# A change to a kernel

A Trainium2 kernel in raw Bass. Each change is traced through the code before it is run; then its result is given, and at the end why.

## The inputs

From the reference program:

~~~python
kernel_name = 'mk_adaln_d1_jaxref_r8_98bcf5'
~~~

The reference program's inputs, by name, type and shape:

~~~text
L0_attn_x: float32 [2, 1024, 128]
L0_attn_c_attn_w: float32 [384, 128]
L0_attn_c_attn_b: float32 [384]
L0_attn_q2l_w: float32 [32, 8]
L0_attn_q2l_b: float32 [32]
L0_attn_kv2l_w: float32 [32, 8]
L0_attn_kv2l_b: float32 [32]
L0_attn_l2o_w: float32 [8, 32]
L0_attn_l2o_b: float32 [8]
L0_attn_wqk_w: float32 [32, 32]
L0_attn_wqk_b: float32 [32]
L0_attn_cproj_w: float32 [128, 128]
L0_attn_cproj_b: float32 [128]
L0_ffn_w_router: float32 [128]
L0_ffn_W1: float32 [128, 512]
L0_ffn_b1: float32 [512]
L0_ffn_W2: float32 [512, 128]
L0_ffn_b2: float32 [128]
L0_c: float32 [2, 128]
L0_wmod: float32 [128, 768]
~~~

## The kernel

This version passes the check below. Parts that the changes do not touch are left out, as marked.

~~~python
from contextlib import ExitStack
import numpy as np
import concourse.bass as bass
from concourse import mybir
F32 = mybir.dt.float32
F32R = mybir.dt.float32r
BF16 = mybir.dt.bfloat16
ACT = mybir.ActivationFunctionType
ALU = mybir.AluOpType
AX = mybir.AxisListType
B, T, C = 2, 1024, 128
H, HD, L = 16, 8, 32
F = 512
KEEP = T // 2
G = 4
NG = H // G
NU = B * NG
# ... lines 18 to 24 stand in the diff
EPS = 1e-5
HALVES = [1, 0]
CHUNKS = [(ph, q, k, max(0, 128 * k - 512 * q), 512 - max(0, 128 * k - 512 * q))
          for ph, q in enumerate(HALVES) for k in range(4 * (q + 1))]
NC = len(CHUNKS)
# ... lines 30 to 33 left out
MAXES = [(ph, i, part, j, max(1, min(G, 512 // max_width(i, part))))
         for ph, q in enumerate(HALVES) for part in range(q, -1, -1) for i in range(4 * q, 4 * q + 4)
         for j in range(0, G, max(1, min(G, 512 // max_width(i, part))))]
NM = len(MAXES)
NM_END = [max(m for m in range(NM) if MAXES[m][0] == ph) + 1 for ph in range(2)]
RING = 3
LAG = 2
# ... lines 41 to 59 stand in the diff
AT = {i: n for n, i in enumerate(BLOCKS)}
FIRST_ROPES = [(0, 1), (1, 1), (1, 0), (0, 0)]
PREP = {(0, 0): ("proj", 0), (0, 1): ("proj", 1), (1, 0): ("proj", 2), (1, 1): ("proj", 3), (2, 0): ("wqk", 0),
        (2, 1): ("proj", 4), (3, 0): ("proj", 5), (4, 0): ("wqk", 1), (4, 1): ("proj", 6), (5, 0): ("proj", 7)}
JOBS = {(NC * (u - 2) + c, p): (*work, u) for u in range(2, NU) for (c, p), work in PREP.items()}
ROPE_STEP = {1: (0, 1), 2: (0, 0), 3: (1, 1), 5: (1, 0)}
# ... lines 66 to 72 stand in the diff
def plan():
    def act_cost(g):
        t, c = divmod(g, NC)
        return (G * CHUNKS[c][4] + STEP_COST + COPY_COST * (c in COPY_STEP) + HIGH_COST * (c in KH_STEP and t + 2 < NU) +
                JOB_COST * sum((g, p) in JOBS for p in range(2)) + sum(LATE_COST + SQRT_COST * (x == ("z", 0)) for x in LATE.get((t, c), ())))
    maxes, turns = {}, {}
    for v, (first, last) in MAX_AT.items():
# ... lines 80 to 83 left out
        for g in range(first, last + 1):
            while items and (g == last or at + cost[items[0]] / 2 < total * sum(act[:g - first + 1]) / sum(act)):
# ... lines 86 to 88 left out
                if m + 1 in NM_END:
                    turns.setdefault(g + 1, []).append(("turn", NM_END.index(m + 1), v))
    steps = []
# ... lines 92 to 98 stand in the diff
            order += mine[:share] + [x for x in rest if x]
            mine = mine[share:]
# ... lines 101 to 117 stand in the diff
        def sb(name, shape, dt=F32):
            return ctx.enter_context(nc.sbuf_tensor(name, shape, dt))
        def sem(name):
            return ctx.enter_context(nc.semaphore(name))
        xs = sb("xs", [128, B * NT, C])
        consts = sb("consts", [128, 272])
        ident = consts[:, 0:128]
        bvb = consts[:, 128:256]
        cols = consts[:, 256:272]
        weights = sb("weights", [128, 1024])
        wqk, cpT = weights[:, 0:128], weights[:, 128:256]
        tri = weights[:, 256:384]
# ... lines 130 to 133 left out
        identb = sb("identb", [128, 128], BF16)
        maskb = sb("maskb", [128, 128], BF16)
# ... lines 136 to 140 left out
        bc = sb("bc", [128, 6, B, C])
        modc = sb("modc", [128, 6, B])
        gate = sb("gate", [128, 10, B])
        yb = sb("yb", [128, 4])
# ... lines 145 to 165 left out
        scol = sb("scol", [128, B * NT])
        wsel = sb("wsel", [128, B * NT])
# ... lines 168 to 172 left out
        late, _ = sb("late", [128, 2 * G * T]), sb("late2", [128, 2 * G * T])
# ... lines 174 to 177 left out
        wqkvT, blockd = extra[:, 770:1154], extra[:, 1154:1282]
        diag = extra[:, 1282:2818].rearrange("p (r b c) -> p r b c", r=6, b=B)
        wraw = extra[0:SR, 2818:3330].rearrange("p (k m) -> p k m", k=4)
        m8 = extra[:, 3330:3458]
        first_w = extra[:, 3715:3907].rearrange("p (a m) -> p a m", a=2)
        l2oT, kvrep, kvb = extra[0:L, 3458:3586], extra[0:L, 3586:3714], extra[0:L, 3714:3715]
# ... lines 184 to 186 left out
        yT = extra[:, 0:1024].rearrange("p (s n) -> p s n", s=2)
        z2 = extra[:, 2050:4098].rearrange("p (t c) -> p t c", c=C)
        res = [extra[:, n:n + 512].rearrange("p (t c) -> p t c", c=C) for n in (1024, 4098)]
        h2T, srow = late[:, 0:2048], late[:, 2048:4096]
        eqm = late[:, 5120:6144]
        proc = late[:, 6144:8192].rearrange("p (t c) -> p t c", c=C)
        actT = parts[:].bitcast(F32).rearrange("p k n -> p (k n)").rearrange("p (s f n) -> p s f n", s=2, f=FT)
        before = [rope[:, n // 2, :].bitcast(BF16)[:, T * (n % 2):T * (n % 2) + T] for n in range(4)] + \
                 [tables[:].bitcast(BF16)[:, T * n:T * n + T] for n in range(4)]
# ... lines 196 to 201 stand in the diff
            return (first_ev, proj_count(0, n)) if u == 0 else (proj_ev, proj_count(u, n) - 8)
        def roped(u, a, half):
            if u == 0:
# ... lines 205 to 211 left out
        x_in = [sem(f"x_in{i}") for i in range(QD)]
        mod_in, qkv_in, attn_in, ffn_in, const_in = (sem(n) for n in (
            "mod_in", "qkv_in", "attn_in", "ffn_in", "const_in"))
        memsets = sem("memsets")
        first_ev, first_rope, pool_gates = (sem(n) for n in ("first_ev", "first_rope", "pool_gates"))
        silu_e, silu_done, mod_mm = (sem(n) for n in ("silu_e", "silu_done", "mod_mm"))
        gates_done, gao_done, diag_done, bc_mm, bc_done = (sem(n) for n in (
            "gates_done", "gao_done", "diag_done", "bc_mm", "bc_done"))
        m8_mm, m8_done, yb_mm, yb_done, wo_mm, wo_done = (sem(n) for n in (
            "m8_mm", "m8_done", "yb_mm", "yb_done", "wo_mm", "wo_done"))
        dve_step = sem("dve_step")
        stats, std_done, zn_done, zn_tr, hT_done = (sem(n) for n in (
            "stats", "std_done", "zn_done", "zn_tr", "hT_done"))
        qk_mm, qkH_done, qkL_done, v_mm, v_done = (sem(n) for n in (
            "qk_mm", "qkH_done", "qkL_done", "v_mm", "v_done"))
        wsplit_done, xadd_done, w2g_done = (sem(n) for n in ("wsplit_done", "xadd_done", "w2g_done"))
        q8_out, s8_in = [sem(f"q8_out{b}") for b in range(B)], sem("s8_in")
        proj_mm, proj_ev, rope_done, rope_step = (sem(n) for n in ("proj_mm", "proj_ev", "rope_done", "rope_step"))
        wqk_mm, qH_done, qL_done, kH_done, kL_done = (sem(n) for n in (
            "wqk_mm", "qH_done", "qL_done", "kH_done", "kL_done"))
        keys_in, queries_in = ([sem(f"{name}{h}") for h in range(2)] for name in ("keys_in", "queries_in"))
        q_staged, k_staged = ([sem(f"{name}{h}") for h in range(2)] for name in ("q_staged", "k_staged"))
        row_in, vu_done = [sem(f"row_in{h}") for h in range(2)], sem("vu_done")
        key_ones, first_s8 = sem("key_ones"), [sem(f"first_s8{h}") for h in range(2)]
        first_mm, first_high = sem("first_mm"), sem("first_high")
        max_mm, max_done, nm_step, nm_done, nm_tr, nmT_done = (sem(n) for n in (
            "max_mm", "max_done", "nm_step", "nm_done", "nm_tr", "nmT_done"))
        score_mm, exp_done, sel_done, pv_mm, o_done = (sem(n) for n in (
            "score_mm", "exp_done", "sel_done", "pv_mm", "o_done"))
        o_tr, ynat_done, yT_mm, yT_done, x1_mm, x1_done = (sem(n) for n in (
# ... lines 242 to 249 stand in the diff
        scratch = nc.dram_tensor("q8_scratch", [128, 4, B * T], F32, kind="Internal").ap()
        staged = nc.dram_tensor("operands", [2, 2, 2, SR, G * 512], F32, kind="Internal").ap()
        block = ctx.enter_context(nc.Block())
        CA, SA, CB, SBC, GA, GAO, GB, GBC, GBS, GB2 = range(10)
        ROWS = [GA, GAO, GB, GBC, GBS, GB2]
        BQ, BK, QB, QRB, KB, KRB, WB, LOB, CPB, B2 = range(10)
# ... lines 256 to 258 left out
        def _(sp):
# ... lines 260 to 276 left out
            def stage(u, a, half):
# ... lines 278 to 283 left out
                rows = staged[u % 2, a, half].rearrange("(s l) (j n) -> s (l j) n", s=3, j=G)
# ... lines 285 to 287 left out
            def load_keys(u, half):
                sp.wait_ge(k_staged[half], 32 * (u + 1))
                if u >= 2:
                    sp.wait_ge(score_mm, 2 * (NC * (u - 2) + LAST[HALVES.index(half)] + 1))
                sp.dma_start(stack[u % 2][0:SR, 1, half].bitcast(F32).rearrange("p j n -> p (j n)"),
                             staged[u % 2, 1, half]).then_inc(keys_in[half], 16)
            def load_first_queries(u, half):
                sp.wait_ge(q_staged[half], 32 * (u + 1))
                sp.dma_start(stack[u % 2][0:SR, 0, half].bitcast(F32).rearrange("p j n -> p (j n)"),
                             staged[u % 2, 0, half]).then_inc(queries_in[half], 16)
# ... lines 298 to 314 left out
            for u in range(1, NU):
                for half in HALVES:
# ... lines 317 to 327 stand in the diff
                sp.wait_ge(fin_done, 4 * (k + 1))
                sp.dma_start(od[:, 4 * i:4 * i + 4, :], proc[:, 4 * i:4 * i + 4, :]).then_inc(out_done, 16)
            sp.wait_ge(out_done, 16 * QD)
        @block.scalar
        def _(act):
            act.dma_start(extra[:, 0:770], d["mod"]).then_inc(mod_in, 16)
            act.dma_start(extra[:, 770:1282], d["qkv"]).then_inc(qkv_in, 16)
            act.dma_start(first_w.rearrange("p a m -> p (a m)"), d["first"]).then_inc(qkv_in, 16)
            act.dma_start(wraw, d["wlat"]).then_inc(attn_in, 16)
            act.dma_start(weights[:], d["weights"]).then_inc(attn_in, 16)
            act.dma_start(extra[0:L, 3458:3715], d["vmap"]).then_inc(attn_in, 16)
            act.wait_ge(mod_in, 16)
            nc.scalar.activation(sig[:, 0:B], cT, ACT.Exp, scale=-1.0).then_inc(silu_e, 1)
# ... lines 341 to 348 left out
            def first_rows(half, a):
                act.wait_ge(first_mm, 2 * (1 - half) + (a if half else 1 - a) + 1)
                nc.scalar.activation(s8[:, a, 512 * half:512 * half + 512], ps[0:SR, FIRST_BANK[half][a], :], ACT.Identity,
                                     bias=cols[0:SR, FIRST_BIAS + a:FIRST_BIAS + a + 1]).then_inc(first_high, 1)
# ... lines 353 to 373 left out
                nc.scalar.activation(rope_tile(u, a, half, rot), ps[:, BANK["proj", n, u], :], ACT.Identity,
                                     bias=bias).then_inc(proj_ev, 1)
# ... lines 376 to 382 left out
            def k_high(u, half):
                act.wait_ge(*roped(u, 1, half))
                if u >= 1:
                    act.wait_ge(k_staged[half], 32 * u)
                nc.scalar.copy(parts[:, 2, 512 * half:512 * half + 512],
                               rope_tile(u, 1, half, 0)).then_inc(kH_done, 1)
            def exps(t, c, pair):
                _, q, k, off, w = CHUNKS[c]
# ... lines 391 to 415 left out
            def o_copy(t, ph):
                q = HALVES[ph]
                act.wait_ge(pv_mm, NC * t + LAST[ph] + 1)
                if t >= 1:
                    act.wait_ge(o_tr, 2 * (t - 1) + ph + 1)
                nc.scalar.copy(oc[:, q], O).then_inc(o_done, 1)
            def gelu(k, f):
# ... lines 423 to 431 left out
            def late(kind, k):
# ... lines 433 to 439 left out
                if kind == "yT":
# ... lines 441 to 443 left out
                    nc.scalar.copy(yT[:, s, :], ps[:, LATE_BANK["yT"][k], :]).then_inc(yT_done, 1)
# ... lines 445 to 451 left out
                elif kind == "zT":
                    act.wait_ge(zT_mm, k + 1)
                    act.wait_ge(score_mm, 2 * NC * (NU - 1))
                    nc.scalar.activation(h2T[:, n5], ps[:, LATE_BANK["zT"][k], :], ACT.Identity,
                                         bias=gate[:, SBC, b:b + 1], scale=gate[:, CB, b:b + 1]).then_inc(h2T_done, 1)
                elif kind == "router":
# ... lines 458 to 471 stand in the diff
                nc.scalar.copy(bc[:].rearrange("p r b c -> p (r b c)")[:, 512 * n:512 * n + 512],
                               ps[:, BANK["rows", n, 0], :]).then_inc(bc_done, 1)
# ... lines 474 to 485 left out
            qk_high(1, 0)
            qk_high(1, 1)
# ... lines 488 to 512 stand in the diff
            for t in range(NU):
                for c in range(NC):
# ... lines 515 to 526 stand in the diff
                        elif kind == "wqk":
                            q_high(u, n)
                        elif kind == "turn":
# ... lines 530 to 540 left out
        def _(pool):
            nc.gpsimd.memset(stack[0][SR:SR + 2, 1].bitcast(F32), 1.0).then_inc(key_ones, 1)
            def rotate(u, a, half):
                for rot, table in ((0, cosT), (1, sinT)):
                    pool.wait_ge(*evicted(u, PROJ.index((a, half, rot))))
                    r = rope_tile(u, a, half, rot)
                    nc.gpsimd.tensor_tensor(r, r, table[:, 512 * half:512 * half + 512], ALU.mult).then_inc(rope_step, 1)
                pool.wait_ge(rope_step, 2 * roped(u, a, half)[1])
                plain, rotated = (rope_tile(u, a, half, rot) for rot in range(2))
                nc.gpsimd.tensor_tensor(plain, plain, rotated, ALU.add).then_inc(rope_done, 1)
# ... lines 551 to 576 left out
            def gates():
                steps = [0]
                def then(ins):
                    steps[0] += 1
                    ins.then_inc(pool_gates, 1)
                    pool.wait_ge(pool_gates, steps[0])
# ... lines 583 to 628 left out
        def _(dve):
            chain = [0]
            def then(ins):
                chain[0] += 1
                ins.then_inc(dve_step, 1)
                dve.wait_ge(dve_step, chain[0])
# ... lines 635 to 672 left out
            def qk_low(i, a):
                dve.wait_ge(qkH_done, 2 * AT[i] + a + 1)
                n = slice(512 * i, 512 * i + 512)
                nc.vector.scalar_tensor_tensor(out=q8[:, 2 * a + 1, n], in0=ps[:, QK_BANK[i][a], :],
                                               scalar=cols[:, BQ + a:BQ + a + 1], in1=q8[:, 2 * a, n].bitcast(F32),
                                               op0=ALU.add, op1=ALU.subtract).then_inc(qkL_done, 1)
            def v_copy(i):
                dve.wait_ge(v_mm, AT[i] + 1)
                nc.vector.tensor_tensor(vnat[:, 4 * i:4 * i + 4, :],
                                        ps[:, V_BANK[i], :].rearrange("p (t c) -> p t c", c=C),
                                        bvb.rearrange("p (o c) -> p o c", o=1).to_broadcast([128, 4, C]),
                                        ALU.add).then_inc(v_done, 1)
# ... lines 685 to 691 left out
            nc.vector.tensor_scalar(wqk, wqk, float(L) ** -0.5, None, ALU.mult).then_inc(wsplit_done, 1)
            nc.vector.tensor_scalar(bqk[:], cols[:, WB:WB + 1], float(L) ** -0.5, None,
                                    ALU.mult).then_inc(wsplit_done, 1)
            def first_low(half, a):
                dve.wait_ge(first_high, 2 * (1 - half) + (a if half else 1 - a) + 1)
                low = s8[32:64, a, 512 * half:512 * half + 512]
                nc.vector.scalar_tensor_tensor(out=low, in0=ps[32:64, FIRST_BANK[half][a], :],
                                               scalar=cols[32:64, FIRST_BIAS + a:FIRST_BIAS + a + 1],
                                               in1=low.bitcast(F32), op0=ALU.add,
# ... lines 701 to 713 stand in the diff
                dve.wait_ge(wo_mm, 1)
                dve.wait_ge(bc_done, 3)
                for b in range(B):
                    ins = nc.vector.tensor_tensor(woT[:, b, :], ps[:, BANK["wo", 0, 0], 0:128], bc[:, 0, b, :], ALU.mult)
                ins.then_inc(wo_done, 1)
            def q_low(u, ph):
# ... lines 720 to 722 left out
                nc.vector.scalar_tensor_tensor(out=parts[:, 1, n], in0=ps[:, BANK["wqk", ph, u], :],
                                               scalar=bqk[:, 0:1], in1=parts[:, 0, n].bitcast(F32),
                                               op0=ALU.add, op1=ALU.subtract).then_inc(qL_done, 1)
            def row_max(v, m):
                _, i, part, j, heads = MAXES[m]
# ... lines 728 to 732 left out
            def row_minima(v, ph):
                half, n = HALVES[ph], 2 * v + ph
                dve.wait_ge(max_done, NM * v + NM_END[ph])
# ... lines 736 to 744 left out
            def load_values(v):
                b, g = v // NG, v % NG
                if v >= 2:
                    dve.wait_ge(pv_mm, NC * (v - 1))
# ... lines 749 to 752 left out
            def norm(t, ph):
# ... lines 754 to 758 left out
                t0 = NT * b + 4 * q
                nc.vector.tensor_tensor(
                    ynat[:, t0:t0 + 4, G * HD * g:G * HD * (g + 1)].rearrange("p t (j e) -> p t j e", e=HD),
# ... lines 762 to 794 stand in the diff
            def late(kind, k):
                s = k % 2
                if kind == "compare":
                    compare(k)
                elif kind == "rank":
                    n = slice(NT * k, NT * k + NT)
                    dve.wait_ge(sig_done, k + 1)
# ... lines 802 to 808 stand in the diff
                    i = ORDER[k]
                    dve.wait_ge(x1_mm, k + 1)
# ... lines 811 to 813 left out
                    dve.wait_ge(xadd_done, B)
                    nc.vector.tensor_tensor(xs[:, 4 * i:4 * i + 4, :],
                                            ps[:, LATE_BANK["x1"][k], :].rearrange("p (t c) -> p t c", c=C),
                                            xs[:, 4 * i:4 * i + 4, :], ALU.add).then_inc(x1_done, 1)
                    dve.wait_ge(x1_done, k + 1)
                    norm_stats(i, stats2)
# ... lines 820 to 826 stand in the diff
                                            ps[:, LATE_BANK["f2"][k], :].rearrange("p (t c) -> p t c", c=C),
                                            bc[:, 5, i // 2:i // 2 + 1, :].to_broadcast([128, 4, C]),
# ... lines 829 to 841 stand in the diff
            def rotate_first(a, half):
                for rot, table in ((0, cosT), (1, sinT)):
                    i = PROJ.index((a, half, rot))
                    dve.wait_ge(proj_mm, proj_count(0, i))
                    nc.vector.scalar_tensor_tensor(out=rope_tile(0, a, half, rot), in0=ps[:, BANK["proj", i, 0], :],
                                                   scalar=cols[:, QB + 2 * a + rot:QB + 2 * a + rot + 1],
                                                   in1=table[:, 512 * half:512 * half + 512], op0=ALU.add,
                                                   op1=ALU.mult).then_inc(first_ev, 1)
                dve.wait_ge(first_ev, 2 * FIRST_ROPES.index((a, half)) + 2)
                nc.vector.tensor_tensor(rope_tile(0, a, half, 0), rope_tile(0, a, half, 0), rope_tile(0, a, half, 1),
                                        ALU.add).then_inc(first_rope, 1)
            def k_low_first(half):
                dve.wait_ge(kH_done, HALVES.index(half) + 1)
# ... lines 855 to 863 left out
            dve.wait_ge(x_in[2], 16)
            norm_stats(2, stats)
# ... lines 866 to 875 stand in the diff
            normalise_first(2)
            parts_out(0)
            rotate_first(1, 0)
            rotate_first(0, 0)
            k_low_first(0)
            normalise_first(3)
# ... lines 882 to 891 stand in the diff
                    row_max(u, n)
                    if n + 1 in NM_END:
                        row_minima(u, NM_END.index(n + 1))
# ... lines 895 to 919 left out
        def _(pe):
            mm = nc.tensor.matmul
# ... lines 922 to 944 left out
            def first_rows(half, a):
                pe.wait_ge(hT_done, AT[half] + 1)
# ... lines 947 to 962 stand in the diff
            def bank_free(kind, n, u, bank=None):
                bank = BANK[kind, n, u] if bank is None else bank
                content_read(bank)
                last[bank] = (kind, n, u)
                return ps[:, bank, :]
            def content_read(bank):
                if bank in last:
# ... lines 970 to 979 left out
                        pe.wait_ge(v_done, AT[m] + 1)
                    elif before_kind == "mod":
# ... lines 982 to 987 stand in the diff
                        pe.wait_ge(bc_done, m + 1)
                    elif before_kind == "wo":
# ... lines 990 to 1003 left out
                    elif before_kind == "router":
                        pe.wait_ge(srow_done, m + 1)
                    elif before_kind == "compare":
                        pe.wait_ge(scol_done, m + 1)
                    elif before_kind == "rank":
                        pe.wait_ge(wsel_done, m + 1)
                    elif before_kind == "f1":
                        pe.wait_ge(gelu_done, m + 1)
# ... lines 1012 to 1023 left out
                mm(bank_free("wqk", ph, u), wqk, rope_tile(u, 0, half, 0),
                   start=True, stop=True).then_inc(wqk_mm, 1)
# ... lines 1026 to 1043 left out
            def turn(v, ph):
# ... lines 1045 to 1049 left out
            def scores(t, c, pair):
                _, q, k, off, w = CHUNKS[c]
# ... lines 1052 to 1059 left out
            def values(t, c):
# ... lines 1061 to 1063 left out
                else:
                    pe.wait_ge(exp_done, 2 * NC * t + 2 * c + 2)
# ... lines 1066 to 1071 left out
            def norm(t, ph):
# ... lines 1073 to 1078 left out
            def first_layer(n):
                k, f = n // FT, n % FT
                i = ORDER[k]
                mm(bank_free("f1", n, 0, bank=F1_BANK[k][f]), w1[:, 128 * f:128 * f + 128],
                   h2T[:, 512 * i:512 * i + 512], start=True, stop=True).then_inc(f1_mm, 1)
            def late(kind, k):
                if kind == "f1":
                    first_layer(k)
                    return
                if kind in ("gelu", "sqrt"):
                    return
# ... lines 1090 to 1096 stand in the diff
                if kind == "yT":
                    pe.wait_ge(ynat_done, 2 * (NG * b + NG - 1) + HALVES.index(i % 2) + 1)
                    for n in range(4):
# ... lines 1100 to 1117 left out
                elif kind == "router":
                    pe.wait_ge(h2T_done, k + 1)
# ... lines 1120 to 1128 stand in the diff
                    bank = ps[:, LATE_BANK["x1"][k], :]
                    for n in range(4):
                        ins = mm(bank[:, 128 * n:128 * n + 128], h2T[:, 512 * i + 128 * n:512 * i + 128 * n + 128],
                                 gate_diag[b], start=False, stop=True, skip_group_check=True)
                    ins.then_inc(res_mm, 1)
                elif kind == "f2":
                    pe.wait_ge(gelu_done, FT * (k + 1))
                    pe.wait_ge(w2g_done, B)
                    for n in range(4):
# ... lines 1138 to 1146 stand in the diff
                                     start=(j == 0), stop=(j == NT - 1))
                    ins.then_inc(rank_mm, 1)
            pe.wait_ge(const_in, 16)
            modulation()
            transposes(1)
            pe.wait_ge(qkv_in, 32)
# ... lines 1153 to 1158 stand in the diff
            project(0, 4)
            project(0, 5)
# ... lines 1161 to 1177 stand in the diff
                elif kind == "turn":
                    turn(u, n)
                elif kind == "wqk":
                    map_q(u, n)
                elif kind == "rows":
                    rows(n)
                elif kind == "wo":
# ... lines 1185 to 1191 stand in the diff
                    pe.wait_ge(key_ones, t + 1)
                for c in range(NC):
                    if c in (0, LAST[0] + 1):
                        pe.wait_ge(row_in[HALVES[CHUNKS[c][0]]], 16 * (t + 1))
# ... lines 1196 to 1223 left out
def lay_out(i):
    f = {k: np.asarray(v) for k, v in i.items()}
    cols = np.zeros((128, 16), np.float32)
# ... lines 1227 to 1234 left out
    cols[:, 7] = np.tile(f["L0_attn_l2o_b"], H)
# ... lines 1236 to 1238 left out
    for a in range(2):
        cols[0:SR, 14 + a] = np.tile(bcn[C * a:C * a + L], 3)
    wlat = np.zeros((3, G, HD, 4, L, G), np.float32)
    wqk = np.zeros((L, G, L, G), np.float32)
# ... lines 1243 to 1253 left out
    tri = (at[None, :] > at[:, None]).astype(np.float32)
    blockd = (at[None, :] // HD == at[:, None] // HD).astype(np.float32)
    return {
# ... lines 1257 to 1261 left out
        "first": np.concatenate([np.tile(wc[C * a:C * a + L].T, (1, 3)) for a in range(2)], 1),
# ... lines 1263 to 1282 left out
~~~

## The check

Each version is built for the chip and then run in the instruction-level simulator with its race detector on. The run must end, and the outputs must be finite and agree with the reference within bounds. A version can fail by a data race, a semaphore race, a deadlock, NaN or inf, wrong values, a read of memory that it has not written, or a refusal by the build. The simulator fills memory that was never written with NaN and refuses most reads of bytes that still belong to an earlier tile.

## Change 1, to the kernel above

~~~diff
--- before.py
+++ after.py
@@ -18,7 +18,6 @@
 NT = T // 128
 QD = B * T // 512
 FT = F // 128
-COMPARES = 3 * NT - 2
 SR = 3 * L
 NEG = -3.0e38
 MASKED = -1.0e30
@@ -41,19 +40,20 @@
 ORDER = [0, 1, 3, 2]
 LATE = {(NU - 2, 0): [("yT", 0)], (NU - 2, 1): [("x1", 0)], (NU - 2, 2): [("yT", 1)], (NU - 2, 3): [("x1", 1)],
         (NU - 2, 6): [("z", 0)], (NU - 2, 8): [("z", 1)],
-        (NU - 1, 0): [("zT", 0)], (NU - 1, 1): [("zT", 1), ("router", 0)], (NU - 1, 2): [("router", 1)],
-        (NU - 1, 3): [("compare", 0)],
-        (NU - 1, 4): [(kind, n) for n in range(2 * FT) for kind in ("f1", "gelu")],
-        (NU - 1, 6): [("f2", 0)], (NU - 1, 8): [("f2", 1)], (NU - 1, 9): [("weights", 0), ("rank", 0)],
-        (NU - 1, 10): [("fin", 0), ("fin", 1)]}
-TAIL = [("values", NC - 2), ("yT", 2), ("values", NC - 1), ("norm", 1), ("sqrt", 0), ("x1", 2), ("yT", 3),
-        ("z", 2), ("x1", 3), ("zT", 2), ("z", 3), ("router", 2), ("f1", 8), ("zT", 3), ("f1", 9), ("gelu", 8),
-        ("router", 3), ("f1", 10), ("compare", 1), ("gelu", 9), ("f1", 11), ("gelu", 10), ("res", 2), ("res", 3),
-        ("f1", 12), ("gelu", 11), ("f1", 13), ("gelu", 12), ("f1", 14), ("gelu", 13), ("f1", 15), ("gelu", 14),
-        ("f2", 2), ("gelu", 15), ("weights", 1), ("rank", 1), ("fin", 2), ("f2", 3), ("fin", 3)]
-LATE_BANK = {"yT": (4, 4, 4, 5), "x1": (5, 5, 0, 1), "zT": (7, 7, 4, 5), "router": (4, 4, 7, 4),
-             "compare": (7,) * 2, "rank": (5,) * 2, "f2": (5, 7, 4, 7)}
-F1_BANK = ((4, 5, 7, 4), (5, 7, 4, 5), (2, 3, 6, 5), (2, 3, 6, 5))
+        (NU - 1, 0): [("zT", 0)], (NU - 1, 2): [("zT", 1), ("router", 0)], (NU - 1, 3): [("router", 1)],
+        (NU - 1, 4): [("compare", 0)] + [(kind, n) for n in range(2 * FT) for kind in ("f1", "gelu")] + [("f2", 0)],
+        (NU - 1, 6): [("f2", 1)], (NU - 1, 7): [("weights", 0), ("rank", 0)], (NU - 1, 8): [("fin", 0), ("fin", 1)],
+        (NU - 1, 11): [("yT", 2)]}
+TAIL = [("values", NC - 2), ("x1", 2), ("values", NC - 1), ("sqrt", 0), ("norm", 1), ("z", 2), ("yT", 3), ("x1", 3),
+        ("zT", 2), ("router", 2), ("z", 3), ("f1", 8), ("compare", 1), ("f1", 9), ("f1", 10), ("zT", 3), ("f1", 11),
+        ("router", 3), ("compare", 2), ("gelu", 8), ("res", 2), ("f1", 12), ("gelu", 9), ("f1", 13), ("gelu", 10),
+        ("f1", 14), ("gelu", 11), ("f1", 15), ("res", 3), ("f2", 2), ("gelu", 12), ("gelu", 13), ("gelu", 14),
+        ("gelu", 15), ("weights", 1), ("rank", 1), ("fin", 2), ("f2", 3), ("fin", 3)]
+COMPARE = [(0, range(NT), (0, T)), (1, range(NT // 2, NT), (T // 2, T)), (1, range(NT // 2), (0, T))]
+COMPARED = [sum(n <= m for n in (0, 1, 1)) for m in range(B)]
+LATE_BANK = {"yT": (4, 4, 4, 4), "x1": (5, 5, 5, 1), "zT": (7, 7, 0, 3), "router": (4, 4, 2, 0),
+             "compare": (7, 2, 2), "rank": (4, 4), "f2": (4, 7, 2, 0)}
+F1_BANK = ((4, 5, 7, 4), (5, 7, 4, 5), (6, 7, 4, 3), (6, 7, 4, 3))
 PROJ = [(a, half, rot) for a in range(2) for half in HALVES for rot in range(2)]
 FIRST_PROJ = [0, 1, 4, 5, 6, 7, 2, 3]
 BLOCKS = [1, 0, 2, 3]
@@ -66,7 +66,7 @@
 KH_STEP = {5: 1, 7: 0}
 KL_STEP = {6: 1, 8: 0}
 NM_PRE = NM_END[0] + 4
-MAX_AT = {0: (0, 2), 1: (3, NC - 1), **{v: (NC * (v - 1) + 1, NC * v - 1) for v in range(2, NU)}}
+MAX_AT = {0: (0, 2), 1: (2, NC - 1), **{v: (NC * (v - 1) + 1, NC * v - 1) for v in range(2, NU)}}
 STEP_COST, COPY_COST, HIGH_COST, JOB_COST, LATE_COST, MAX_COST = 400, 600, 600, 650, 800, 90
 SQRT_COST = 2600
 COPY_STEP = [(LAST[ph] + LAG + 1) % NC for ph in range(2)]
@@ -92,7 +92,7 @@
     for g in range(NC * NU):
         t, c = divmod(g, NC)
         mine, order = list(maxes.get(g, ())), []
-        norm = [("norm", 1, t - 1)] if c == 3 and t else [("norm", 0, t)] if c == NC - 1 else []
+        norm = [("norm", 1, t - 1)] if c == 3 and t else [("norm", 0, t)] if c == NC - 1 - (t == NU - 1) else []
         for left, rest in ((4, [("scores", 0, t)]), (3, [JOBS.get((g, 0))] + [("scores", 1, t)]),
                            (2, turns.get(g, []) + [("values", 0, t)]), (1, [JOBS.get((g, 1))] + norm)):
             share = -(-len(mine) // left)
@@ -101,17 +101,20 @@
         steps.append(order)
     return steps
 STEPS = plan()
-BEHIND = {4: [("rows", 0, 0)], 6: [("proj", 0, 1), ("proj", 1, 1)], 8: [("rows", 1, 0), ("proj", 2, 1)],
-          9: [("proj", 3, 1)], 10: [("rows", 2, 0)], 12: [("wo", 0, 0)], 16: [("wqk", 0, 1)], 17: [("proj", 4, 1)],
-          18: [("proj", 5, 1)], 22: [("wqk", 1, 1)], 23: [("proj", 6, 1)], 24: [("proj", 7, 1)],
-          NM_END[0] - 1: [("turn", 0, 0)]}
+BEHIND = {3: [("proj", 0, 1), ("proj", 1, 1)], 4: [("proj", 2, 1), ("proj", 3, 1)], 6: [("rows", 1, 0)], 8: [("rows", 2, 0)],
+          10: [("wo", 0, 0)], 13: [("wqk", 0, 1)], 14: [("proj", 4, 1)], 15: [("proj", 5, 1)],
+          19: [("wqk", 1, 1)], 20: [("proj", 6, 1)], 21: [("proj", 7, 1)], NM_END[0] - 1: [("turn", 0, 0)]}
 PRE = [x for m in range(NM_PRE) for x in [("max", m, 0)] + BEHIND.get(m, [])]
 BANKS = (4, 5, 7)
+PRE_BANKS = (5, 6, 0, 2, 7, 1, 3, 4)
 BANK = {("proj", 0, 0): 5, ("proj", 1, 0): 7, ("proj", 4, 0): 4, ("proj", 5, 0): 0, ("wqk", 0, 0): 2, ("proj", 6, 0): 3,
         ("proj", 7, 0): 5, ("proj", 2, 0): 7, ("proj", 3, 0): 1, ("wqk", 1, 0): 3}
 FIRST_BANK = {1: (2, 3), 0: (5, 3)}
-BANK.update({x: BANKS[n % 3] for n, x in enumerate(PRE + [y for order in STEPS for y in order
-                                                         if y[0] not in ("scores", "values")] + [("norm", 1, NU - 1)])})
+TURN = PRE.index(("turn", 0, 0))
+BANK.update({x: PRE_BANKS[n % 8] for n, x in enumerate(PRE[:TURN])})
+BANK.update({x: BANKS[n % 3] for n, x in enumerate(PRE[TURN:] + [y for order in STEPS for y in order if y[0] not in (
+    "scores", "values")] + [("norm", 1, NU - 1)])})
+BANK["rows", 0, 0] = 4
 T_BANK, QK_BANK, V_BANK = (1, 0, 4, 5), ((0, 2), (7, 1), (0, 2), (7, 1)), (6, 4, 6, 4)
 def adaln_block(nc, d, out):
     with ExitStack() as ctx:
@@ -196,6 +199,8 @@
         ps = ctx.enter_context(nc.psum_tensor("ps", [128, 8, 512], F32))
         E = [ps[:, 0:2, :], ps[:, 2:4, :]]
         O = ps[:, 6, :]
+        GT_COUNT = [sum(1 + (128 * j > COMPARE[m][2][0]) + (128 * (j + 1) < COMPARE[m][2][1])
+                        for m in range(n + 1) for j in COMPARE[m][1]) + (NT // 2 if n == 2 else 0) for n in range(3)]
         def proj_count(u, n):
             return 8 * u + (FIRST_PROJ.index(n) if u == 0 else n) + 1
         def evicted(u, n):
@@ -242,8 +247,8 @@
             "o_tr", "ynat_done", "yT_mm", "yT_done", "x1_mm", "x1_done"))
         stats2, std2, z2_done, zT_mm, h2T_done, sc_mm, srow_done = (sem(n) for n in (
             "stats2", "std2", "z2_done", "zT_mm", "h2T_done", "sc_mm", "srow_done"))
-        f1_mm, gelu_done, f2_mm, proc_done, res_step, res_done, res_mm = (sem(n) for n in (
-            "f1_mm", "gelu_done", "f2_mm", "proc_done", "res_step", "res_done", "res_mm"))
+        f1_mm, gelu_done, f2_half, f2_mm, proc_done, res_step, res_done, res_mm = (sem(n) for n in (
+            "f1_mm", "gelu_done", "f2_half", "f2_mm", "proc_done", "res_step", "res_done", "res_mm"))
         scol_mm = sem("scol_mm")
         scol_done, gt_done, rank_mm, sig_done, wsel_done, fin_done, out_done = (sem(n) for n in (
             "scol_done", "gt_done", "rank_mm", "sig_done", "wsel_done", "fin_done", "out_done"))
@@ -317,11 +322,12 @@
                     stage(u, 0, half)
                 if u + 1 < NU:
                     load_s8(u + 1)
+                if u == 1:
+                    for half in HALVES:
+                        load_first_queries(u, half)
                 for half in HALVES:
                     stage(u, 1, half)
                 for half in HALVES:
-                    if u == 1:
-                        load_first_queries(u, half)
                     load_keys(u, half)
             od = out.rearrange("b (t p) c -> p (b t) c", p=128)
             for k, i in enumerate(ORDER):
@@ -458,14 +464,14 @@
                     act.wait_ge(sc_mm, k + 1)
                     nc.scalar.copy(srow[:, n5], ps[:, LATE_BANK["router"][k], :]).then_inc(srow_done, 1)
                 elif kind == "weights":
-                    act.wait_ge(scol_done, k + 1)
+                    act.wait_ge(scol_done, COMPARED[k])
                     nc.scalar.activation(sig[:, NT * k:NT * k + NT], scol[:, NT * k:NT * k + NT], ACT.Exp,
                                          scale=-1.0).then_inc(sig_done, 1)
-            def diagonals():
+            def diagonals(first):
                 act.wait_ge(gao_done, 1)
-                for n, which in enumerate(ROWS):
+                for n in range(first, first + 3):
                     for b in range(B):
-                        ins = nc.scalar.activation(diag[:, n, b, :], ident, ACT.Copy, scale=gate[:, which, b:b + 1])
+                        ins = nc.scalar.activation(diag[:, n, b, :], ident, ACT.Copy, scale=gate[:, ROWS[n], b:b + 1])
                 ins.then_inc(diag_done, 1)
             def rows_out(n):
                 act.wait_ge(bc_mm, n + 1)
@@ -488,25 +494,27 @@
             deviation(3)
             qk_high(0, 0)
             qk_high(0, 1)
+            diagonals(0)
             modulated(2)
+            diagonals(3)
             k_high(0, 0)
             qk_high(2, 0)
             qk_high(2, 1)
+            rows_out(0)
             q_high(0, 1)
             modulated(3)
             qk_high(3, 0)
             qk_high(3, 1)
-            diagonals()
             nc.scalar.activation(yb[:, 2:3], epsc[:], ACT.Exp)
             for kind, n, u in PRE:
                 if kind == "turn":
                     turned(u, n)
                 elif kind == "proj":
                     projected(u, n)
+                    if n == 7:
+                        k_high(1, 1)
                 elif kind == "wqk":
                     q_high(u, n)
-                    if n == 1:
-                        k_high(1, 1)
                 elif kind == "rows":
                     rows_out(n)
             k_high(1, 0)
@@ -515,12 +523,17 @@
                     g = NC * t + c
                     for kind, n, u in STEPS[g]:
                         if kind == "scores":
+                            if t == NU - 1 and n == 0:
+                                if c == COPY_STEP[0]:
+                                    o_copy(t, 0)
+                                if c == COPY_STEP[1]:
+                                    o_copy(t - 1, 1)
                             exps(t, c, n)
                             if n == 1 and c in LAST and t + 2 < NU:
                                 load_queries(t + 2, LAST.index(c))
-                            if n == 0 and c == COPY_STEP[0]:
+                            if n == 0 and c == COPY_STEP[0] and t < NU - 1:
                                 o_copy(t, 0)
-                            if n == 0 and c == COPY_STEP[1] and t >= 1:
+                            if n == 0 and c == COPY_STEP[1] and 1 <= t < NU - 1:
                                 o_copy(t - 1, 1)
                         elif kind == "proj":
                             projected(u, n)
@@ -701,13 +714,13 @@
                                                op1=ALU.subtract).then_inc(first_s8[half], 1)
             def output_map():
                 dve.wait_ge(m8_mm, 1)
-                nc.vector.tensor_tensor(m8, ps[:, 2, 0:128], blockd, ALU.mult).then_inc(m8_done, 1)
+                nc.vector.tensor_tensor(m8, ps[:, 6, 0:128], blockd, ALU.mult).then_inc(m8_done, 1)
                 dve.wait_ge(yb_mm, 1)
-                nc.vector.tensor_tensor(yb[:, 0:1], ps[:, 3, 0:1], cols[:, LOB:LOB + 1], ALU.add).then_inc(yb_done, 1)
+                nc.vector.tensor_tensor(yb[:, 0:1], ps[:, 6, 128:129], cols[:, LOB:LOB + 1], ALU.add).then_inc(yb_done, 1)
             def output_constant():
                 dve.wait_ge(yb_mm, 2)
                 dve.wait_ge(pool_gates, 17)
-                then(nc.vector.tensor_tensor(yb[:, 1:2], ps[:, 3, 1:2], cols[:, CPB:CPB + 1], ALU.add))
+                then(nc.vector.tensor_tensor(yb[:, 1:2], ps[:, 6, 129:130], cols[:, CPB:CPB + 1], ALU.add))
                 nc.vector.tensor_scalar(gate[:, GAO, :], gate[:, GA, :], yb[:, 1:2], None,
                                         ALU.mult).then_inc(gao_done, 1)
             def output_map_gated():
@@ -762,33 +775,38 @@
                     o[:, :, 0:HD].rearrange("p (t j) e -> p t j e", j=G),
                     rec.rearrange("p (t j) o -> p t j o", j=G).to_broadcast([128, 4, G, HD]),
                     ALU.mult).then_inc(ynat_done, 1)
-            def compare(b):
+            def compare(m):
+                b, tiles, (lo, hi) = COMPARE[m]
                 S = srow[:, T * b:T * b + T]
-                dve.wait_ge(scol_mm, b + 1)
-                nc.vector.tensor_copy(scol[:, NT * b:NT * b + NT],
-                                      ps[:, LATE_BANK["compare"][b], 0:NT]).then_inc(scol_done, 1)
-                if b:
+                n = slice(NT * b + tiles[0], NT * b + tiles[-1] + 1)
+                dve.wait_ge(scol_mm, m + 1)
+                nc.vector.tensor_copy(scol[:, n], ps[:, LATE_BANK["compare"][m], 0:len(tiles)]).then_inc(scol_done, 1)
+                if m:
                     dve.wait_ge(rank_mm, b)
                 else:
                     for done in (qH_done, qL_done, kH_done, kL_done, rope_done):
                         dve.wait_ge(done, 4 * (NU - 1) if done is rope_done else 2 * NU)
-                dve.wait_ge(scol_done, b + 1)
-                if b:
-                    dve.wait_ge(gt_done, COMPARES * b)
-                for j in range(NT):
+                dve.wait_ge(scol_done, m + 1)
+                if m:
+                    dve.wait_ge(gt_done, GT_COUNT[m - 1])
+                if m == 2:
+                    for j in range(NT // 2, NT):
+                        nc.vector.tensor_scalar(before[j][:, 0:lo + T // 2], S[:, 0:lo + T // 2],
+                                                scol[:, NT * b + j:NT * b + j + 1], None, ALU.is_lt).then_inc(gt_done, 1)
+                for j in tiles:
                     blk = slice(128 * j, 128 * (j + 1))
                     ins = nc.vector.scalar_tensor_tensor(out=eqm[:, blk], in0=S[:, blk],
                                                          scalar=scol[:, NT * b + j:NT * b + j + 1],
                                                          in1=tri, op0=ALU.is_equal, op1=ALU.mult)
                 then(ins)
-                for j in range(NT):
+                for j in tiles:
                     sj = scol[:, NT * b + j:NT * b + j + 1]
                     gj, blk = before[j], slice(128 * j, 128 * (j + 1))
-                    if j:
-                        nc.vector.tensor_scalar(gj[:, 0:128 * j], S[:, 0:128 * j], sj, None,
+                    if 128 * j > lo:
+                        nc.vector.tensor_scalar(gj[:, lo:128 * j], S[:, lo:128 * j], sj, None,
                                                 ALU.is_lt).then_inc(gt_done, 1)
-                    if j < NT - 1:
-                        nc.vector.tensor_scalar(gj[:, 128 * (j + 1):], S[:, 128 * (j + 1):], sj, None,
+                    if 128 * (j + 1) < hi:
+                        nc.vector.tensor_scalar(gj[:, 128 * (j + 1):hi], S[:, 128 * (j + 1):hi], sj, None,
                                                 ALU.is_le).then_inc(gt_done, 1)
                     nc.vector.scalar_tensor_tensor(out=gj[:, blk], in0=S[:, blk], scalar=sj, in1=eqm[:, blk],
                                                    op0=ALU.is_lt, op1=ALU.add).then_inc(gt_done, 1)
@@ -802,7 +820,7 @@
                     then(nc.vector.tensor_scalar(sig[:, n], sig[:, n], 1.0, None, ALU.add))
                     then(nc.vector.reciprocal(sig[:, n], sig[:, n]))
                     dve.wait_ge(rank_mm, k + 1)
-                    nc.vector.scalar_tensor_tensor(out=wsel[:, n], in0=ps[:, LATE_BANK["rank"][0], 0:NT],
+                    nc.vector.scalar_tensor_tensor(out=wsel[:, n], in0=ps[:, LATE_BANK["rank"][k], 0:NT],
                                                    scalar=float(KEEP), in1=sig[:, n], op0=ALU.is_lt,
                                                    op1=ALU.mult).then_inc(wsel_done, 1)
                 elif kind == "x1":
@@ -820,7 +838,7 @@
                 elif kind == "z":
                     dve.wait_ge(std2, k + 1)
                     normalise(ORDER[k], z2, in_bank(k) if k >= 2 else xs).then_inc(z2_done, 1)
-                elif kind == "f2":
+                elif kind == "f2" and k < QD - 1:
                     i = ORDER[k]
                     dve.wait_ge(f2_mm, k + 1)
                     nc.vector.tensor_tensor(proc[:, 4 * i:4 * i + 4, :],
@@ -829,13 +847,22 @@
                                             ALU.add).then_inc(proc_done, 1)
                 elif kind == "fin":
                     dve.wait_ge(wsel_done, k // 2 + 1)
-                    dve.wait_ge(proc_done, k + 1)
+                    if k < QD - 1:
+                        dve.wait_ge(proc_done, k + 1)
                     if k >= 2:
                         dve.wait_ge(res_mm, k - 1)
                     else:
                         dve.wait_ge(res_done, k + 1)
                     for n in range(4):
                         t = 4 * ORDER[k] + n
+                        if k == QD - 1 and n % 2 == 0:
+                            dve.wait_ge(*((f2_mm, QD) if n else (f2_half, QD)))
+                            nc.vector.tensor_tensor(proc[:, t:t + 2, :],
+                                                    ps[:, LATE_BANK["f2"][k], 128 * n:128 * n + 256].rearrange(
+                                                        "p (t c) -> p t c", c=C),
+                                                    bc[:, 5, B - 1:B, :].to_broadcast([128, 2, C]),
+                                                    ALU.add).then_inc(proc_done, 1)
+                            dve.wait_ge(proc_done, k + 1 + n // 2)
                         nc.vector.scalar_tensor_tensor(out=proc[:, t, :], in0=proc[:, t, :], scalar=wsel[:, t:t + 1],
                                                        in1=(in_bank(k) if k >= 2 else res[k])[:, n, :], op0=ALU.mult,
                                                        op1=ALU.add).then_inc(fin_done, 1)
@@ -866,10 +893,14 @@
             first_low(1, 1)
             rotate_first(0, 1)
             rotate_first(1, 1)
+            output_map()
+            nc.vector.tensor_copy(identb[:], ident).then_inc(memsets, 1)
+            nc.vector.tensor_scalar(maskb[:], tri, MASKED, None, ALU.mult).then_inc(memsets, 1)
             q_low(0, 0)
             k_low_first(1)
             first_low(0, 1)
             first_low(0, 0)
+            output_constant()
             dve.wait_ge(x_in[3], 16)
             norm_stats(3, stats)
             parts_out(1)
@@ -882,10 +913,6 @@
             q_low(0, 1)
             parts_out(2)
             parts_out(3)
-            nc.vector.tensor_copy(identb[:], ident).then_inc(memsets, 1)
-            nc.vector.tensor_scalar(maskb[:], tri, MASKED, None, ALU.mult).then_inc(memsets, 1)
-            output_map()
-            output_constant()
             load_values(0)
             for kind, n, u in PRE:
                 if kind == "max":
@@ -947,16 +974,17 @@
                 mm(bank_free("first", half, a, bank=FIRST_BANK[half][a])[0:SR, :], first_w[:, a, :],
                    hT[:, 512 * half:512 * half + 512], start=True, stop=True).then_inc(first_mm, 1)
             def value_map():
-                mm(bank_free("m8", 0, 0, bank=2)[:, 0:128], l2oT, kvrep, start=True, stop=True).then_inc(m8_mm, 1)
-                bank = bank_free("yb", 0, 0, bank=3)
-                mm(bank[:, 0:1], l2oT, kvb, start=True, stop=True).then_inc(yb_mm, 1)
+                bank = bank_free("m8", 0, 0, bank=6)
+                mm(bank[:, 0:128], l2oT, kvrep, start=True, stop=True).then_inc(m8_mm, 1)
+                mm(bank[:, 128:129], l2oT, kvb, start=True, stop=True).then_inc(yb_mm, 1)
+            def value_constant():
                 pe.wait_ge(yb_done, 1)
-                mm(bank[:, 1:2], cpT, yb[:, 0:1], start=True, stop=True).then_inc(yb_mm, 1)
+                mm(bank_free("yb", 0, 0, bank=6)[:, 129:130], cpT, yb[:, 0:1], start=True, stop=True).then_inc(yb_mm, 1)
             def output_map():
                 pe.wait_ge(m8_done, 1)
                 mm(bank_free("wo", 0, 0)[:, 0:128], m8, cpT, start=True, stop=True).then_inc(wo_mm, 1)
             def rows(n):
-                pe.wait_ge(diag_done, 1)
+                pe.wait_ge(diag_done, 2)
                 mm(bank_free("rows", n, 0), ones[:], diag.rearrange("p r b c -> p (r b c)")[:, 512 * n:512 * n + 512],
                    start=True, stop=True).then_inc(bc_mm, 1)
             last = {}
@@ -982,6 +1010,7 @@
                         pe.wait_ge(gates_done, 4)
                     elif before_kind == "m8":
                         pe.wait_ge(m8_done, 1)
+                        pe.wait_ge(yb_done, 1)
                     elif before_kind == "yb":
                         pe.wait_ge(gao_done, 1)
                     elif before_kind == "rows":
@@ -1090,7 +1119,6 @@
                 i = ORDER[k]
                 b, s, n5 = i // 2, k % 2, slice(512 * i, 512 * i + 512)
                 if kind == "x1" and k >= 2:
-                    pe.wait_ge(exp_done, 2 * NC * NU)
                     pe.wait_ge(xadd_done, B)
                 if kind in LATE_BANK:
                     bank = bank_free(kind, k, 0, bank=LATE_BANK[kind][k])
@@ -1120,9 +1148,10 @@
                     pe.wait_ge(ffn_in, 32)
                     mm(bank, wrb, h2T[:, n5], start=True, stop=True).then_inc(sc_mm, 1)
                 elif kind == "compare":
-                    pe.wait_ge(srow_done, 2 * (k + 1))
-                    for n in range(NT):
-                        ins = nc.tensor.transpose(bank[:, n:n + 1], srow[0:1, T * k + 128 * n:T * k + 128 * n + 128],
+                    cb, tiles, _ = COMPARE[k]
+                    pe.wait_ge(srow_done, 2 + k)
+                    for n, j in enumerate(tiles):
+                        ins = nc.tensor.transpose(bank[:, n:n + 1], srow[0:1, T * cb + 128 * j:T * cb + 128 * j + 128],
                                                   ident[0:1, 0:1])
                     ins.then_inc(scol_mm, 1)
                 elif kind == "res":
@@ -1138,9 +1167,11 @@
                         for f in range(FT):
                             ins = mm(bank[:, 128 * n:128 * n + 128], actT[:, s, f, 128 * n:128 * n + 128],
                                      w2g[:, b, f, :], start=(f == 0), stop=(f == FT - 1))
+                        if n == 1:
+                            ins.then_inc(f2_half, 1)
                     ins.then_inc(f2_mm, 1)
                 elif kind == "rank":
-                    pe.wait_ge(gt_done, COMPARES * (k + 1))
+                    pe.wait_ge(gt_done, GT_COUNT[COMPARED[k] - 1])
                     for n in range(NT):
                         for j in range(NT):
                             ins = mm(bank[:, n:n + 1], before[j][:, 128 * n:128 * n + 128], onesb[:, 0:1],
@@ -1153,6 +1184,7 @@
             first_rows(1, 0)
             first_rows(1, 1)
             pe.wait_ge(wsplit_done, 4)
+            value_map()
             project(0, 0)
             project(0, 1)
             transposes(0)
@@ -1161,17 +1193,18 @@
             map_q(0, 0)
             first_rows(0, 1)
             first_rows(0, 0)
+            value_constant()
             project_block(1)
             project_block(0)
             for n in FIRST_PROJ[4:]:
                 project(0, n)
             transposes(2)
             project_block(2)
+            pe.wait_ge(memsets, 9)
+            rows(0)
             map_q(0, 1)
             transposes(3)
             project_block(3)
-            value_map()
-            pe.wait_ge(memsets, 9)
             for kind, n, u in PRE:
                 if kind == "max":
                     max_scores(u, n)
@@ -1185,7 +1218,7 @@
                     output_map()
                 else:
                     project(u, n)
-            for bank in (0, 1, 2, 3):
+            for bank in (0, 1, 2, 3, 6):
                 content_read(bank)
             for t in range(NU):
                 if t < 2:
~~~

### Trace

1. Hunks, in order.
- Constants: COMPARES goes; LATE, TAIL, LATE_BANK and F1_BANK change; COMPARE (three parts) and COMPARED come in.
- MAX_AT[1] starts at step 2. plan() puts the last unit's norm 0 at c = 10.
- BEHIND is renumbered, PRE before the turn cycles over eight banks, and `rows 0` gets bank 4.
- GT_COUNT and semaphore `f2_half` are new.
- SP loads the first queries of u = 1 earlier.
- ACT: `weights` waits COMPARED, `diagonals` is split in two, `rows_out(0)` and `k_high(1, 1)` move, and `o_copy` precedes `exps` in the last unit.
- DVE: m8 and yb are read from bank 6; compare is split; f2 of k = 3 moves into `fin` in two halves; output_map and output_constant move up.
- PE: value_map writes bank 6 and runs early; value_constant is split off; rows wait diag_done 2; the exp_done wait before x1 is removed; compare, f2 and rank are adjusted; bank 6 joins the final content_read.

2. GT_COUNT against the increments. Part 0 has j = 0 and 7 giving 2 each and six tiles giving 3, so 22, which is the old 3*8-2. Part 1 has tiles 4 to 7 with range 512..1024: 2+3+3+2 = 10, total 32. Part 2 has tiles 0 to 3 giving 2+3+3+3 = 11, plus 4 for columns 0:512 of tiles 4 to 7, total 47. The DVE loops increment exactly so. COMPARED = [1, 3], so rank waits 22 and 47.

3. Does part 1 read scores that exist? ORDER[2] = 3, so router 2 writes columns 1536:2048, the upper half of batch 1. Part 1 waits `srow_done` 2+1 = 3 and reads tiles 4 to 7. Part 2 waits 4. Columns 0:512 for tiles 4 to 7 use is_lt, the same relation as columns before the tile. The values are right.

4. Late banks. x1 3 uses bank 1 and follows ("values", NC-1), where PE waits `sel_done`, which GpSimd raises behind its own wait for `exp_done` 2*NC*t+2*c+2 = 192, every exponential. F1's bank 6 follows norm 1, which transposes the copy of O. The removed wait is covered.

5. x1 2 must stay in bank 5 until fin 2, yet the last norm 1 now follows it. Which bank is that norm in? With NC = 12 and NU = 8, and taking diagonal widths of 128, 256, 384 and 512 (max_width is omitted), NM = 27+11 = 38 and NM_PRE = 31. PRE from the turn holds 5 entries. STEPS hold 7+38+228 = 273 maxima, 15 turns, 60 jobs and 15 norms: 363. The index is 368, and 368 % 3 = 2 gives bank 7. Norm 0 at 367 gets bank 5, but earlier than x1 2. Bank 5 survives on that assumption.

6. Tail order for a cycle. f1 12 needs bank 6, so gelu 8; ACT reaches gelu 8 after router 3, which PE issued earlier. f1 15 needs gelu 11, with f1 11 already issued. rank 1 in bank 4 follows f1 14 and needs gelu 14, reached by ACT after gelu 13. DVE's part 1 waits rank_mm 1, from step 7. No cycle appears.

7. value_constant needs yb_done from DVE output_map, whose own waits are only for the two matmuls of value_map. project_block(0) reuses bank 6 for V after `gao_done`, raised by output_constant after first_low(0, 0); both first_rows(0, ·) matmuls precede value_constant on PE. ACT diagonals(0) waits the same gao_done. rows(0) waits diag_done 2, from diagonals(3) after modulated(2), whose transposes precede rows(0). rows_out(0) precedes q_high(0, 1). The order progresses. The attn_in waits are omitted; wsplit_done 4 stands before value_map, and one of the DVE instructions that raise it scales `wqk`, a part of `weights`.

8. o_copy in the last unit: at c = 10 it waits pv_mm 12*7+8, and values of chunk 7 are issued at step 9 with LAG 2. At c = 2 it waits 84, met by the values issued at step 1. Placing it before exps closes no loop.

9. value_map puts two outputs in one bank:
`mm(bank[:, 0:128], l2oT, kvrep, ...).then_inc(m8_mm, 1)` and then `mm(bank[:, 128:129], l2oT, kvb, ...).then_inc(yb_mm, 1)`, both bank 6. DVE runs `dve.wait_ge(m8_mm, 1)` and reads `ps[:, 6, 0:128]`. Does anything hold that read until the second matmul ends? m8_mm reaches 1 at the first matmul. The yb_mm wait stands after the read. PE has no wait between its two matmuls. TensorE may therefore write column 128 while VectorE reads columns 0:128, on the same bank and all four quadrants. Before the change these were banks 2 and 3. The Trainium skill (PSUM) says that two engines in one bank and quadrant at once collide even at disjoint columns. The bytes are disjoint, but the bank access is unordered.

10. The second half of bank 6 is ordered: value_constant waits m8_done and yb_done through bank_free, so its write follows both reads. output_constant waits yb_mm 2.

11. f2 of k = 3, bank 0: `if n == 1: ins.then_inc(f2_half, 1)`, and PE goes on to n = 2 and 3, eight more matmuls in columns 256:512 of bank 0. DVE in fin 3 waits `(f2_half, QD)`, value 4, raised in the fourth f2, and reads columns 0:256 of bank 0. Only the second half waits f2_mm. This read is meant to overlap the writes, again on one bank and all quadrants. Whether the two meet depends on how early DVE finishes fin 2; no semaphore prevents it.

12. The remaining f2 changes hold: proc of k = 3 is written two tiles at a time, `proc_done` is waited at 4 and 5, and the increments are 3+1 and 3+2. The operands are legal: one PSUM tensor input and a bf16 SBUF output for `before`.

13. Weighing. Counts, values, late banks and engine order hold. The weak places are the same-bank overlaps of steps 9 and 11; the first is met at start-up, the second at the tail. The byte ranges are disjoint, so a detector that looks only at bytes would let them by. One that treats a PSUM bank as the unit reports an unordered PE write and DVE read. The forecast is a PSUM bank conflict, first at bank 6 in output_map, with a pass as the main alternative.

Verdict before the run: it fails with a data race (chance of passing: 42 in 100).

### Result

The version failed with a data race.

~~~text
PsumBankConflict: PSUM bank conflict (core 0): DVE READ(ps) and the earlier PE WRITE(ps) both use PSUM bank 0, partitions 0-31, and nothing orders them: the earlier instruction is PE instruction #1837 and engine DVE is only synchronized with PE instructions through #1829.
Prior Instruction I-6594 :  PE Matmult out=[dt.float32@ps_set+384:[[4096, 128], [1, 128]]] in=[dt.float32@w2g_set+896:[[1024, 128], [1, 128]], dt.float32@parts_set+3968:[[4096, 128], [1, 128]]] start_tensor_calc=False stop_tensor_calc=True tile_size=(128, 128) tile_position=(0, 0)  update:S[f2_mm]++1
Current Instruction I-3140 : DVE TensorTensor wait:S[f2_half]>=4 out=[dt.float32@late_set+7168:[[8192, 128], [1, 256]]] in=[dt.float32@ps_set:[[4096, 128], [1, 256]], dt.float32@bc_set+1408:[[1536, 128], [0, 2], [1, 128]]] op=AluOpType.add  update:S[proc_done]++1
~~~

## Trying a fix

Step 11 found this: DVE waits `f2_half` >= 4 at PE #1829, while #1837, eight matmuls later, writes columns 384:512 of bank 0. The halves need separate banks. Bank 7, left by f1 13, is covered by the `gelu_done` 16 wait and keeps the overlap.

~~~diff
--- before.py
+++ after.py
@@ -859,5 +859,5 @@
                             dve.wait_ge(*((f2_mm, QD) if n else (f2_half, QD)))
                             nc.vector.tensor_tensor(proc[:, t:t + 2, :],
-                                                    ps[:, LATE_BANK["f2"][k], 128 * n:128 * n + 256].rearrange(
+                                                    ps[:, 7 if n else LATE_BANK["f2"][k], 128 * n:128 * n + 256].rearrange(
                                                         "p (t c) -> p t c", c=C),
                                                     bc[:, 5, B - 1:B, :].to_broadcast([128, 2, C]),
@@ -1170,4 +1170,6 @@
                         if n == 1:
                             ins.then_inc(f2_half, 1)
+                            if k == QD - 1:
+                                bank = bank_free(kind, k, 0, bank=7)
                     ins.then_inc(f2_mm, 1)
                 elif kind == "rank":
~~~

Matmuls after `f2_half` now write bank 7, and DVE reads that bank only after `f2_mm` 4. Bank 0 has no later write. No count changes. Bank 6 at start-up is ordered, since `rotate_first` before `output_map` waits for projections issued after `value_map`. The remaining risks are left-out lines that touch bank 7 and a fault hidden behind this one; a pass is likely. Chance of passing: 87 in 100.

The patched version passed the check.

The pass confirms that the two halves of the fourth f2, in banks 0 and 7, are ordered for the check; the patched version was not run on a chip. The patch cures the fault: DVE can still read the first half while PE writes the second, and no part of the change is given up. That bank 6 is ordered rests on the left-out body of `project`. The printed code shows no other place to mend.

## Why change 1 failed

The rule that decides the case is in the message, which counts a PSUM bank and its partitions, and the Trainium skill's PSUM page states it too: two engines must not use one bank and quadrant at once, even at disjoint columns.

The kernel before change 1 kept all of a tile's f2 in one bank as well, but DVE waited for the whole tile (`dve.wait_ge(f2_mm, k + 1)`).

A chip would be harmed when the accesses meet: the skill page gives a `PSUM_COLLISION` error and mostly wrong data for the reader. That timing was not run.

The trace in hindsight. The forecast had the right kind of fault but the wrong first place: step 13 put the conflict "first at bank 6 in output_map", while the message names bank 0. Step 11 decided the case correctly.

Step 9 goes wrong at "the bank access is unordered". Before `output_map()` DVE runs `rotate_first(0, 1)`, which waits `proj_mm` for projections 0 and 1. PE issues both after `value_map()`, and the skill says matmuls complete in program order, so both of its bank 6 writes are finished by then. The increment of `proj_mm` is in left-out lines, but the patched version left bank 6 as it was and passed.

Step 5 rested on assumed widths, and step 7 left the omitted `attn_in` waits open. The results settle that an unordered overlap of two engines in one bank and quadrant is reported even where the bytes are disjoint.

To carry over. When a change lets VectorE or ScalarE read part of a matmul result early, check that no later TensorE write to the same PSUM bank and quadrants is left unordered with that read. Before calling such a pair unordered, also look for earlier waits of the reader on later matmuls.
